# A change to a kernel

A Trainium2 kernel in raw Bass. Each change is traced through the code before it is run; then its result is given, and at the end why.

## The inputs

From the reference program:

~~~python
kernel_name = 'mk_perceiver_d2_seqx_r2_0c2e60'
~~~

The reference program's inputs, by name, type and shape:

~~~text
x: float32 [4, 128, 512]
ctx_1024: float32 [4, 2048, 512]
L0_xattn_Wq: float32 [512, 512]
L0_xattn_bq: float32 [512]
L0_xattn_Wk: float32 [512, 512]
L0_xattn_bk: float32 [512]
L0_xattn_Wv: float32 [512, 512]
L0_xattn_bv: float32 [512]
L0_xattn_Wo: float32 [512, 512]
L0_xattn_bo: float32 [512]
L0_attn_W_in: float32 [2320, 512]
L0_attn_conv_w: float32 [1280, 4]
L0_attn_conv_b: float32 [1280]
L0_attn_dt_bias: float32 [16]
L0_attn_A_log: float32 [16]
L0_attn_D_param: float32 [16]
L0_attn_norm_w: float32 [1024]
L0_attn_W_out: float32 [512, 1024]
L0_ffn_gate_w: float32 [8, 512]
L0_ffn_gate_b: float32 [8]
L0_ffn_expert_bias: float32 [8]
L0_ffn_w1: float32 [8, 512, 2048]
L0_ffn_b1: float32 [8, 2048]
L0_ffn_w2: float32 [8, 2048, 512]
L0_ffn_b2: float32 [8, 512]
L1_xattn_w_q: float32 [512, 512]
L1_xattn_b_q: float32 [512]
L1_xattn_w_kv: float32 [512, 1024]
L1_xattn_b_kv: float32 [1024]
L1_xattn_w_out: float32 [512, 512]
L1_xattn_b_out: float32 [512]
L1_attn_Wq: float32 [512, 512]
L1_attn_bq: float32 [512]
L1_attn_Wk: float32 [512, 512]
L1_attn_bk: float32 [512]
L1_attn_Wv: float32 [512, 512]
L1_attn_bv: float32 [512]
L1_attn_Wo: float32 [512, 512]
L1_attn_bo: float32 [512]
L1_ffn_gate_w: float32 [8, 512]
L1_ffn_w_gate: float32 [8, 256, 512]
L1_ffn_w_up: float32 [8, 256, 512]
L1_ffn_w_down: float32 [8, 512, 256]
~~~

## The kernel

This version passes the check below. Parts that the changes do not touch are left out, as marked.

~~~python
from contextlib import ExitStack
import math
import concourse.bass as bass
from concourse import mybir
F32 = mybir.dt.float32
ALU = mybir.AluOpType
ACT = mybir.ActivationFunctionType
AX = mybir.AxisListType
P = 128
B = 4
T = B * P
D = 512
KD = D // P
Z = 2048
ZB = 512
NZB = Z // ZB
ZC = Z // P
H = 16
DK = D // H
G = H // 4
# ... lines 21 to 27 left out
FQ = FF // 4
# ... lines 29 to 51 left out
class Tiles:
# ... lines 53 to 55 left out
        self.number, self.reader, self.count = {}, {}, {}
# ... lines 57 to 65 left out
    def wait_free(self, pe, key):
        n = self.number[key] - self.banks
        if n >= 0:
            old = self.keys[n]
            pe.wait_ge(self.read[self.reader[old]], self.count[old])
    def wait_ready(self, eng, key):
        eng.wait_ge(self.ready, self.number[key] + 1)
    def wait_read(self, eng, key):
        eng.wait_ge(self.read[self.reader[key]], self.count[key])
    def signal(self, key):
        return self.read[self.reader[key]]
def build(nc, a, out):
    ctx = ExitStack()
    with ctx:
        def sb(name, shape):
            return ctx.enter_context(nc.sbuf_tensor(name, shape, F32))
        def sem(name):
            return ctx.enter_context(nc.semaphore(name))
        F32R = mybir.dt.float32r
        def overlay(name, at, shape, dt=F32):
            size = 4 * math.prod(shape[1:])
            assert at + size <= OVERLAY, name
            return nc.alloc_sbuf_tensor_at(name, shape, dt, offset=overlay_at + at)
        X = sb("X", [P, B, D])
        xn = sb("xn", [P, B, D])
        cols = sb("cols", [P, NCOL])
        bv0 = sb("bv0", [P, D])
        heads_of = sb("heads_of", [P, 4])
        ident = sb("ident", [P, P])
        ramp8 = sb("ramp8", [P, E])
        stats = sb("stats", [P, B, 6])
        mv = sb("mv", [P, B, 2])
        small = sb("small", [P, 8, B])
        gat = sb("gat", [P, 6, B * E])
        topv = sb("topv", [P, 4, B])
# ... lines 101 to 106 stand in the diff
        rinv = sb("rinv", [P, 4, H])
# ... lines 108 to 114 stand in the diff
        sb("fence", [P, (OVERLAY + 32) // 4])
# ... lines 116 to 125 stand in the diff
        wq0 = overlay("wq0", 124 * KB, [P, KD, D])
        probs = overlay("probs", 132 * KB, [P, Z])
# ... lines 128 to 135 stand in the diff
        rows = overlay("rows", 144 * KB, [P, NROW])
        dts = overlay("dts", 171 * KB, [P, 10, B * H])
        causal = overlay("causal", 174 * KB, [P, 4, P])
        upper = overlay("upper", 176 * KB, [P, P])
        later = overlay("later", 177 * KB, [P, P])
        count = overlay("count", 178 * KB, [P, P])
        ones = overlay("ones", 178 * KB + 512, [P, P])
        own = overlay("own", 179 * KB, [P, 8])
        route = overlay("route", 180 * KB, [P, 8, 2 * E])
        rank = overlay("rank", 181 * KB, [P, 2, B, E])
# ... lines 146 to 201 left out
        ps = ctx.enter_context(nc.psum_tensor("ps", [P, 8, 512], F32))
        def col(name, i=0):
            return cols[:, COL[name][0] + i:COL[name][0] + i + 1]
# ... lines 205 to 218 left out
        ctx_loaded = [sem(f"ctx_loaded{j}") for j in range(NZB)]
        ctx_split = sem("ctx_split")
        ctx_summed = sem("ctx_summed")
        w_loaded = sem("w_loaded")
        w_split = sem("w_split")
# ... lines 224 to 238 stand in the diff
        probs_ready = sem("probs_ready")
        turned = sem("turned")
        probsT_read = {"act": sem("probsT_act"), "dve": sem("probsT_dve")}
        pv_done = sem("pv_done")
        norm_step = sem("norm_step")
        o_written = sem("o_written")
# ... lines 245 to 299 left out
        tiles1 = Tiles(s1, plan1)
# ... lines 301 to 334 left out
        QSCALE = 1.0 / math.sqrt(DK)
        NORMS = ["n0", "n1", "n2", "n3", "n4", "n5"]
        def value_tiles(i):
            i = i % H
            return ([i], 1) if i < 8 else ([], 0) if i < 12 else ([2 * i - 24, 2 * i - 23], 0)
        PROLOGUE = NZB + ZC // 2
# ... lines 341 to 346 stand in the diff
        @block.sync
        def _(sp):
            def wait_in_loop(semaphore, value):
                sp.wait_ge(semaphore, value)
                sp.sem_inc(sp_waited, 1)
            sp.dma_start(X[:], a["x"].rearrange("b p d -> p b d")).then_inc(x_loaded, 16)
            sp.dma_start(cols[:], a["cols"]).then_inc(consts_loaded, 16)
            sp.dma_start(bv0[:], a["bv0"]).then_inc(consts_loaded, 16)
            sp.dma_start(wq0[:], a["wq0"]).then_inc(w0_loaded, 16)
# ... lines 356 to 369 stand in the diff
            sp.wait_ge(o_written, B * G + 2)
            sp.dma_start(rows[:], a["rows"]).then_inc(rows_loaded, 16)
            def quarter_loads(e, q):
                sp.dma_start(w1q[q], a["w1"][bass.ds(e, 1), q].rearrange("o p f -> (o p) f"))\
                  .then_inc(w1_loaded[q], 16)
                sp.dma_start(w2q[q], a["w2"][bass.ds(e, 1), q].rearrange("o p k f -> (o p) k f"))\
                  .then_inc(w2_loaded[q], 16)
            sp.wait_ge(gated_ready, B)
            for q in range(4):
                quarter_loads(0, q)
            sp.wait_ge(tiles2.read["dve"], tiles2.count[("mo", B - 1)])
            sp.dma_start(b2, a["b2"]).then_inc(b2_loaded, 16)
            for dst, src in ((ctx_head, "ctx_head"), (wqA, "wqA"), (wkA, "wkA"), (wvA, "wvA"), (woA, "woA")):
                sp.dma_start(dst, a[src]).then_inc(wD_loaded, 16)
# ... lines 384 to 390 left out
            sp.wait_ge(experts_known[0], 1)
            with sp.Fori(E, TILES) as t:
                tile_loads(t, sp.value_load(expert_int[0:1, bass.ds(t - E, 1)], min_val=0, max_val=E - 1))
            sp.wait_ge(h_written, 4 * TILES + 4)
            for dst, src in ((wqB, "wqB"), (wkB, "wkB"), (wvB, "wvB"), (woB, "woB")):
                sp.dma_start(dst, a[src]).then_inc(wE_loaded, 16)
            sp.wait_ge(tiles3.ready, tiles3.number[("o3", B - 1)] + 1)
# ... lines 398 to 405 left out
            sp.wait_ge(experts_known[1], 1)
            for t in range(E, TILES):
                sp.wait_ge(down_done, t + 1)
                small_loads(t % 2, sp.value_load(expert_int[0:1, t - E:t - E + 1], min_val=0, max_val=E - 1))
            for b in range(B):
                sp.wait_ge(out_copied[b % 2], b // 2 + 1)
                sp.dma_start(out[b], X[:, b]).then_inc(stored, 16)
            sp.wait_ge(stored, B * 16)
        @block.gpsimd
        def _(pool):
            def near_diagonal(m, start, keep, fill, pattern, channel, made, count):
                pool.memset(m, start).then_inc(made, 1)
                pool.wait_ge(made, count)
                pool.affine_select(out=m, in_=m, compare_op=keep, fill=fill, base=0, pattern=pattern,
                                   channel_multiplier=channel).then_inc(made, 1)
            near_diagonal(ident[:], 0.0, ALU.not_equal, 1.0, [[-1, P]], 1, consts_made, 1)
            pool.iota(ramp8[:], [[-1, E]], base=E, channel_multiplier=0, allow_small_or_imprecise_dtypes=True)\
                .then_inc(consts_made, 1)
            pool.memset(heads_of[:], 0.0).then_inc(consts_made, 1)
            for r in range(4):
# ... lines 426 to 431 stand in the diff
                pool.wait_ge(ctx_summed, m + 1)
                pool.tensor_tensor(ctx_lo[:, j, k], ctx_raw[:, j, k], ctx_hi[:, j, k].bitcast(F32), ALU.subtract)\
# ... lines 434 to 442 stand in the diff
            near_diagonal(causal[:], 0.0, ALU.is_gt, -MASK, [[0, 4], [-1, P]], 1, masks_made, 5)
            pool.memset(ones[:], 1.0).then_inc(masks_made, 1)
            pool.iota(count[:], [[1, P]], base=0, channel_multiplier=0, allow_small_or_imprecise_dtypes=True)\
                .then_inc(masks_made, 1)
            pool.iota(own[:], [[0, 8]], base=0, channel_multiplier=1, allow_small_or_imprecise_dtypes=True)\
# ... lines 448 to 452 left out
            for b in range(B):
                tiles2.wait_read(pool, ("xt", b, 1))
                pool.tensor_tensor(xD[:, b], xtok[:, b], row("d_param"), ALU.mult).then_inc(xD_ready, 1)
# ... lines 456 to 458 left out
            pool.tensor_copy(ident_r[:], ident[:]).then_inc(mask_rounded, 1)
            for st in ("3", "4"):
                base, first = (0, 0) if st == "3" else (4 * B, 1)
                for n in range(4 * B):
# ... lines 463 to 465 left out
                    pool.tensor_tensor(v, v, scale[:, b % 2, r * 4:(r + 1) * 4].unsqueeze(2).to_broadcast([P, G, P - first]),
                                       ALU.mult).then_inc(sm_scaled, 1)
        @block.scalar
        def _(act):
# ... lines 470 to 480 left out
            def turn_read_one(tiles, st, dst, b):
                tiles.wait_ready(act, (st, "turn", b))
                act.activation(dst[:, :, b * P:(b + 1) * P],
                               ps[:, tiles.bank((st, "turn", b))].rearrange("p (k t) -> p k t", k=KD),
                               ACT.Copy).then_inc(tiles.read["act"], 1)
            std(0)
            act.wait_ge(w_loaded, 16)
            for n in range(2):
# ... lines 489 to 508 stand in the diff
                for c in range(2):
                    act.activation(probs[:, c * 1024:(c + 1) * 1024],
                                   ps[:, 2 * c:2 * c + 2].rearrange("p a z -> p (a z)"), ACT.Exp,
                                   bias=negmax[:, i % 2, 0:1], accum_out=rsum[:, (i // 4) % 2, i % 4, c:c + 1])\
                       .then_inc(probs_ready, 1)
            def probs_read(s, q):
                act.wait_ge(turned, 4 * s + (q + 1 + 4))
                act.activation(probsT[:, q], ps[:, 4].rearrange("p (c q) -> p c q", c=4), ACT.Copy)\
                   .then_inc(probsT_read["act"], 1)
            def context_rounded(batch, n):
                j, k = n // 2, slice(n % 2 * 2, n % 2 * 2 + 2)
# ... lines 520 to 552 stand in the diff
            act.wait_ge(pad_zero, 1)
            preb = pre.rearrange("p m (b t) -> p m b t", b=B)
# ... lines 555 to 559 left out
            for m in range(CB):
                tiles2.wait_ready(act, ("xbc", m))
                act.activation(preb[:, m, :, TAPS - 1:], ps[:, tiles2.bank(("xbc", m))].rearrange("p (b t) -> p b t", b=B),
                               ACT.Copy).then_inc(tiles2.read["act"], 1)
# ... lines 564 to 579 left out
            for b in range(B):
                for f in range(2):
                    tiles2.wait_ready(act, ("xt", b, f))
                    act.activation(xtok[:, b, f * 512:(f + 1) * 512], ps[:, tiles2.bank(("xt", b, f))],
                                   ACT.Copy).then_inc(tiles2.read["act"], 1)
# ... lines 585 to 593 left out
            act.sem_inc(sq_ready, 1)
            act.wait_ge(dt_in, 3)
            act.activation(small[:, 6], small[:, 5], ACT.Sqrt).then_inc(sq_ready, 1)
            for b in range(B):
                for f in range(2):
                    tiles2.wait_ready(act, ("gturn", b, f))
                    act.activation(gT[:, 4 * f:4 * f + 4, b * P:(b + 1) * P],
                                   ps[:, tiles2.bank(("gturn", b, f))].rearrange("p (k t) -> p k t", k=4),
                                   ACT.Copy).then_inc(tiles2.read["act"], 1)
# ... lines 603 to 605 left out
            act.activation(onehotT, ps[0:E, tiles2.bank("oneT")], ACT.Copy).then_inc(tiles2.read["act"], 1)
# ... lines 607 to 610 left out
            with act.Fori(0, TILES) as t:
                for q in range(4):
                    act.wait_ge(h_quarter, t * 4 + q + 1)
                    act.wait_ge(quarter_done, t * 4 + q + 3)
                    for m in range(4):
                        ins = act.activation(hT[q % 2][:, m], ps[:, q % 2, m * P:(m + 1) * P], ACT.Relu,
                                             bias=w1q[q][:, KD * FQ + m:KD * FQ + m + 1])
# ... lines 618 to 622 left out
            def small_attention(st, norm, kbias, wait_w):
                std(norm)
                turn_read(tiles3, "n" + st, xnT)
                for m in range(G):
                    tiles3.wait_ready(act, ("k" + st, m))
                    act.activation(kT[:, m], ps[:, tiles3.bank(("k" + st, m))], ACT.Identity,
                                   bias=col(kbias, m)).then_inc(tiles3.read["act"], 1)
# ... lines 630 to 690 left out
        def _(dve):
# ... lines 692 to 705 left out
            def layernorm(n, with_stats=True):
# ... lines 707 to 715 left out
                dve.tensor_scalar(small[:, 0], mv[:, :, 1], EPS, None, ALU.add).then_inc(var_ready[n], 1)
                dve.wait_ge(std_ready[n], 1)
                rsqrt(small[:, 0], small[:, 1], small[:, 2])
                for b in range(B):
                    dve.tensor_scalar(xn[:, b], X[:, b], mv[:, b, 0:1], small[:, 1, b:b + 1],
                                      ALU.subtract, ALU.mult).then_inc(xn_ready[n], 1)
# ... lines 722 to 738 left out
            for n in range(2):
                dve.wait_ge(w_hi_made, n + 1)
                dve.tensor_tensor(w_lo[:, n], w_raw[:, n], w_hi[:, n].bitcast(F32), ALU.subtract).then_inc(w_split, 1)
            dve.wait_ge(consts_loaded, 32)
            def context_sum(batch, n):
                j, k = n // 2, slice(n % 2 * 2, n % 2 * 2 + 2)
                dve.wait_ge(ctx_loaded[j], batch * 16 + 16)
                dst = csum_blk[:, j, k] if isinstance(batch, int) else \
                    csum_blk[:, bass.ds(batch * NZB + j, 1), k].rearrange("p o k -> p (o k)")
                dve.tensor_reduce(dst, ctx_raw[:, j, k], AX.X, ALU.add).then_inc(ctx_summed, 1)
            for n in range(2 * NZB):
                context_sum(0, n)
            for m in range(G):
                tiles1.wait_ready(dve, ("q0", m))
                dve.tensor_scalar(xn[:, :, m * P:(m + 1) * P],
# ... lines 754 to 796 stand in the diff
                    ins = dve.tensor_reduce(negmax[:, i % 2, 1 + c:2 + c], ps[:, 2 * c:2 * c + 2], AX.XY, ALU.max)
                ins.then_inc(max_part, 1)
                dve.wait_ge(max_part, s + 1)
                dve.tensor_scalar(negmax[:, i % 2, 0:1], negmax[:, i % 2, 1:2], negmax[:, i % 2, 2:3], -1.0,
                                  ALU.max, ALU.mult).then_inc(max_ready, 1)
            def probs_read(s, q):
# ... lines 803 to 857 stand in the diff
            layernorm(1, with_stats=False)
            preb = pre.rearrange("p m (b t) -> p m b t", b=B)
            def silu(m):
                dve.wait_ge(conv_sig, m + 1)
                dve.tensor_tensor(conv[:, m], conv[:, m], sig[:, m % 4], ALU.mult).then_inc(conv_ready, 1)
            for m in range(CB):
                cm = conv[:, m].rearrange("p (b t) -> p b t", b=B)
                tiles2.wait_read(dve, ("xbc", m))
                step(dve.tensor_scalar(cm, preb[:, m, :, 0:P], col("conv_w", m * TAPS), col("conv_b", m),
# ... lines 867 to 876 left out
            for b in range(B):
                tiles2.wait_ready(dve, ("dt", b))
                dve.tensor_tensor(dts[:, 0, b * H:(b + 1) * H], ps[:, tiles2.bank(("dt", b)), 0:H],
                                  row("dt_bias"), ALU.add).then_inc(tiles2.read["dve"], 1)
# ... lines 881 to 884 left out
            dve.tensor_scalar(dts[:, 3], dts[:, 2], 1.0, None, ALU.add).then_inc(dt_in, 1)
# ... lines 886 to 899 left out
            for n, (b, f) in enumerate([(b, f) for b in range(B) for f in range(2)]):
                dve.wait_ge(z_sig, n + 1)
                dve.tensor_tensor(zsil[:, b, f * 512:(f + 1) * 512], ps[:, tiles2.bank(("z", b, f))],
                                  sig[:, n % 4], ALU.mult).then_inc(tiles2.read["dve"], 1)
            def segments(n):
# ... lines 905 to 908 left out
                dve.tensor_tensor(seg[:, n % 4].rearrange("p (h j) -> p h j", h=4),
                                  later[:].unsqueeze(1).to_broadcast([P, 4, P]),
                                  dts[:, 9, o:o + 4].unsqueeze(2).to_broadcast([P, 4, P]),
                                  ALU.mult).then_inc(seg_ready, 1)
# ... lines 913 to 1057 left out
            def small_attention(st, norm, qbias, vbias, obias):
# ... lines 1059 to 1085 left out
                def factors(b):
                    some, t, u = (sums[:, b % 2, i] for i in range(3))
                    first = pr[b % 2].rearrange("p r (g z) -> p (r g) z", g=G)[:, :, 0]
# ... lines 1089 to 1110 left out
            dve.sem_inc(choice_ready, 1)
# ... lines 1112 to 1134 left out
        def _(pe):
# ... lines 1136 to 1149 left out
            def by_token(tiles, key, xT, b, w, lo, hi, chunks=KD):
                tiles.wait_free(pe, key)
                for k in range(chunks):
# ... lines 1153 to 1159 stand in the diff
            pe.sem_inc(probsT_read["dve"], 1)
            pe.sem_inc(o_written, 2)
            pe.sem_inc(quarter_done, NW)
            pe.sem_inc(h_written, 4)
            for l in range(2):
                pe.sem_inc(y_written[l], 1)
                pe.sem_inc(combined[l], 1)
            pe.sem_inc(down_done, 2)
            pe.sem_inc(hu_ready, 1)
            pe.wait_ge(consts_made, 8)
            turn(tiles1, "n0", xn, lambda b: pe.wait_ge(xn_ready[0], b + 1))
            tiles1.wait_read(pe, ("n0", "turn", B - 1))
            pe.wait_ge(w0_loaded, 16)
            for m in range(G):
                by_channel(tiles1, ("q0", m), wq0, m, xnT0)
            tiles1.wait_read(pe, ("q0", G - 1))
            def three(out, a_hi, a_lo, b_hi, b_lo, first, last):
# ... lines 1177 to 1196 stand in the diff
                    for k in range(KD):
# ... lines 1198 to 1217 stand in the diff
                pe.wait_ge(probs_ready, 2 * s + (q // 2 + 3))
                pe.wait_ge(probsT_read[READER[q % 2]], 2 * s + (q // 2 + 1))
                for c in range(4 * q, 4 * q + 4):
                    ins = pe.transpose(ps[:, 4 + q % 2, (c % 4) * P:(c % 4 + 1) * P],
                                       probs[:, c * P:(c + 1) * P], ident[:])
                ins.then_inc(turned, 1)
            def values(s, i, n, q):
                g, r = (i // 4) % G, i % 4
# ... lines 1226 to 1276 stand in the diff
            for b in range(B):
                by_token(tiles2, ("o0", b), xnT, b, wo0, 0, D)
            turn(tiles2, "n1", xn, lambda b: pe.wait_ge(xn_ready[1], b + 1))
# ... lines 1280 to 1283 left out
            for b in range(B):
                by_token(tiles2, ("dt", b), xnT, b, w_zdt, DI, DI + H)
# ... lines 1286 to 1366 left out
            def combine(l, t):
                pe.wait_ge(y_written[l], t + 2)
                pe.wait_ge(put_ready[l], t + 1)
                for b in range(B):
                    for y in (y_hi, y_lo):
                        ins = pe.matmul(ps[:, 4 + b], put[:, b * P:(b + 1) * P], y[:], start=False, stop=False,
                                        skip_group_check=True)
# ... lines 1374 to 1382 left out
            def project(t, q):
# ... lines 1384 to 1408 left out
            def small_attention(st, norm, wq, wk, wv, wo, kvT):
# ... lines 1410 to 1428 left out
                def scores(b):
# ... lines 1430 to 1449 left out
                def values(b):
                    key = ("pv" + st, b)
                    if b == 0:
                        tiles3.wait_read(pe, ("v" + st, B - 1))
                    tiles3.wait_read(pe, ("t" + st, b, 3))
                    tiles3.wait_free(pe, key)
                    for g in range(G):
                        for r in range(4):
                            h = 4 * g + r
                            ins = pe.matmul(ps[r * DK:(r + 1) * DK, tiles3.bank(key), g * P:(g + 1) * P],
                                            vt[:, b, h * DK:(h + 1) * DK], prT[:, r, g * P:(g + 1) * P],
                                            start=True, stop=True)
                    ins.then_inc(tiles3.ready, 1)
# ... lines 1463 to 1518 left out
def kernel(**inputs):
# ... lines 1520 to 1525 left out
    ctx = v["ctx_1024"]
# ... lines 1527 to 1570 left out
~~~

## The check

Each version is built for the chip and then run in the instruction-level simulator with its race detector on. The run must end, and the outputs must be finite and agree with the reference within bounds. A version can fail by a data race, a semaphore race, a deadlock, NaN or inf, wrong values, a read of memory that it has not written, or a refusal by the build. The simulator fills memory that was never written with NaN and refuses most reads of bytes that still belong to an earlier tile. The race detector takes semaphore waits and drains, with what follows from them, as order. Queue order serves between TensorE's matmuls and transposes, except in the row-tile case below; on another engine it does not order a compute instruction's write after an earlier compute instruction's read, whatever the distance. It also counts as data races, when nothing orders them, two engines on one PSUM bank and 32-partition quadrant, reads included; two matmuls from different row tiles of one tiling mode into one bank and quadrant; and two Pool instructions in which different Q7 cores both read or both write the same 16 partitions, the cores being counted from each operand's start partition. A wait on an engine's compute instruction covers its earlier compute instructions. Most reads of SBUF or PSUM bytes last written under another tensor's name are refused, padding included.

## Change 1, to the kernel above

~~~diff
--- before.py
+++ after.py
@@ -101,6 +101,8 @@
         onehot = sb("onehot", [P, B, E])
         csum_blk = sb("csum_blk", [P, B * NZB, KD])
         csum = sb("csum", [P, KD, B])
+        fold = sb("fold", [P, DK])
+        OT = sb("OT", [P, P])
         negmax = sb("negmax", [P, 2, 4])
         rsum = sb("rsum", [P, 2, 4, 2])
         osum = sb("osum", [P, 3, 4])
@@ -108,7 +110,6 @@
         row_max = sb("row_max", [P, 2, 4, 4])
         sums = sb("sums", [P, 2, 3, H])
         scale = sb("scale", [P, 2, H])
-        q_rounded = ctx.enter_context(nc.sbuf_tensor("q_rounded", [P, P], F32R))
         KB = 1024
         OVERLAY = 184 * KB
         overlay_at = -(-nc.sbuf_base // 32) * 32
@@ -116,10 +117,8 @@
         ctx_raw = overlay("ctx_raw", 36 * KB, [P, NZB, KD, ZB])
         ctx_hi = overlay("ctx_hi", 4 * KB, [P, NZB, KD, ZB], F32R)
         ctx_lo = overlay("ctx_lo", 36 * KB, [P, NZB, KD, ZB], F32R)
-        K_hi = overlay("K_hi", 0, [P, ZB], F32R)
-        K_lo = overlay("K_lo", 2 * KB, [P, ZB], F32R)
-        K_pair = [[overlay(f"K_pair{n}{m}", (68 + 16 * n + 8 * m) * KB, [P, Z], F32R) for m in range(2)]
-                  for n in range(2)]
+        K_tile = [overlay(f"K_tile{n}", 2 * n * KB, [P, ZB]) for n in range(2)]
+        K_rows = [overlay(f"K_rows{n}", (68 + 8 * n) * KB, [P, 4, ZB]) for n in range(2)]
         w_raw = overlay("w_raw", 84 * KB, [P, 2, KD, D])
         V = [overlay(f"V{n}", (100 + 16 * n) * KB, [P, ZC, 2 * P]) for n in range(2)]
         xnT0 = overlay("xnT0", 116 * KB, [P, KD, T])
@@ -128,8 +127,7 @@
         probsT = overlay("probsT", 140 * KB, [P, 4, 4, P])
         w_hi = overlay("w_hi", 148 * KB, [P, 2, KD, D], F32R)
         w_lo = overlay("w_lo", 164 * KB, [P, 2, KD, D], F32R)
-        q_hi = overlay("q_hi", 180 * KB, [P, 4, P], F32R)
-        q_lo = overlay("q_lo", 182 * KB, [P, 4, P], F32R)
+        q_rows = [overlay(f"q_rows{n}", (180 + 2 * n) * KB, [P, 4, P]) for n in range(2)]
         ARENA = 136 * 256
         arena = overlay("arena", 0, [P, ARENA])
         xnT = overlay("xnT", 136 * KB, [P, KD, T])
@@ -224,15 +222,16 @@
         masks_made = sem("masks_made")
         pool_step = sem("pool_step")
         q_ready = sem("q_ready")
-        q_hi_made = sem("q_hi_made")
-        q_zeroed = sem("q_zeroed")
-        k_hi_paired = sem("k_hi_paired")
-        k_lo_paired = sem("k_lo_paired")
+        q_copied = sem("q_copied")
+        k_moved = [sem(f"k_moved{j}") for j in range(NZB)]
         w_hi_made = sem("w_hi_made")
         ctx_hi_made = sem("ctx_hi_made")
         kv_tile = sem("kv_tile")
-        kv_hi = sem("kv_hi")
-        kv_read = sem("kv_read")
+        k_read = sem("k_read")
+        v_read = sem("v_read")
+        fold_made = sem("fold_made")
+        ot_read = sem("ot_read")
+        folded = sem("folded")
         scores_ready = sem("scores_ready")
         max_part = sem("max_part")
         max_ready = sem("max_ready")
@@ -341,6 +340,8 @@
         def tiles_before(i):
             return sum(1 + len(value_tiles(n)[0]) for n in range(i))
         assert tiles_before(H) == 2 * H
+        def values_before(i):
+            return sum(len(value_tiles(n)[0]) for n in range(i))
         def kv_bank(tile):
             return tile % 8 if isinstance(tile, int) and tile < PROLOGUE else 7
         block = ctx.enter_context(nc.Block())
@@ -356,14 +357,28 @@
             sp.dma_start(w_raw[:], a["w_kv0"]).then_inc(w_loaded, 16)
             for j in range(NZB):
                 sp.dma_start(ctx_raw[:, j], a["ctxT"][0, j]).then_inc(ctx_loaded[j], 16)
+            def move_k(k, g, j):
+                wait_in_loop(k_read, k + 1)
+                for r in range(4):
+                    sp.dma_start(K_rows[g % 2][j * DK:(j + 1) * DK, r], K_tile[j % 2][r * DK:(r + 1) * DK])\
+                      .then_inc(k_moved[j], 16)
+            for j in range(NZB):
+                move_k(j, 0, j)
+            for i in range(2):
+                move_k(NZB + i, 1, i)
             with sp.Fori(0, B - 1) as b:
-                for j in range(NZB):
-                    wait_in_loop(kv_tile, b * 2 * H + (PROLOGUE + tiles_before(8 + j) + 1))
-                    sp.dma_start(ctx_raw[:, j], a["ctxT"][bass.ds(b + 1, 1), j].rearrange("o p k z -> (o p) k z"))\
-                      .then_inc(ctx_loaded[j], 16)
+                for i in range(2, H + 2):
+                    move_k(b * H + (NZB + i), (i // 4 + 1) % G, i % 4)
+                    if 8 <= i < 8 + NZB:
+                        j = i - 8
+                        wait_in_loop(kv_tile, b * 2 * H + (PROLOGUE + tiles_before(i) + 1))
+                        sp.dma_start(ctx_raw[:, j], a["ctxT"][bass.ds(b + 1, 1), j].rearrange("o p k z -> (o p) k z"))\
+                          .then_inc(ctx_loaded[j], 16)
+            for i in range(2, H - G):
+                move_k((B - 1) * H + NZB + i, i // 4 + 1, i % 4)
             sp.wait_ge(kv_tile, PROLOGUE + 2 * H * B - 12)
-            sp.wait_ge(k_hi_paired, B * G * NZB)
-            sp.wait_ge(k_lo_paired, B * G * NZB)
+            for j in range(NZB):
+                sp.wait_ge(k_moved[j], 64 * B * G)
             sp.dma_start(wo0, a["wo0"]).then_inc(wo0_loaded, 16)
             for dst, src in ((w_xbc, "w_xbc"), (w_zdt, "w_zdt"), (w_out, "w_out")):
                 sp.dma_start(dst, a[src]).then_inc(wB_loaded, 16)
@@ -426,6 +441,23 @@
                 pool.wait_ge(consts_made, 4 + r)
                 pool.memset(heads_of[r * DK:(r + 1) * DK, r:r + 1], 1.0).then_inc(consts_made, 1)
             pool.wait_ge(consts_made, 8)
+            for r in range(1, 4):
+                first = ident[:, 0:DK] if r == 1 else fold[:]
+                pool.tensor_tensor(fold[:], first, ident[:, r * DK:(r + 1) * DK], ALU.add).then_inc(fold_made, 1)
+                pool.wait_ge(fold_made, r)
+            def queries(n, batch, g, splits):
+                if not (isinstance(n, int) and n < 2):
+                    pool.wait_ge(scores_ready, n * 8 - 8)
+                pool.wait_ge(ctx_split, splits)
+                for r in range(4):
+                    d = slice(r * DK, (r + 1) * DK)
+                    own = xn[d, batch, g * P:(g + 1) * P] if isinstance(batch, int) else \
+                        xn[d, bass.ds(batch, 1), g * P:(g + 1) * P].rearrange("p o t -> p (o t)")
+                    for j in range(NZB):
+                        ins = pool.tensor_copy(q_rows[g % 2][j * DK:(j + 1) * DK, r], own)
+                    ins.then_inc(q_copied, 1)
+                    pool.wait_ge(q_copied, n * 4 + (r + 1))
+                pool.sem_inc(q_ready, 1)
             def split_context(m, n):
                 j, k = n // 2, slice(n % 2 * 2, n % 2 * 2 + 2)
                 pool.wait_ge(ctx_hi_made, m + 1)
@@ -434,9 +466,19 @@
                     .then_inc(ctx_split, 1)
             for n in range(2 * NZB):
                 split_context(n, n)
+            for m in range(G):
+                tiles1.wait_read(pool, ("q0", m))
+            queries(0, 0, 0, 2 * NZB)
+            queries(1, 0, 1, 2 * NZB)
             with pool.Fori(0, B - 1) as b:
-                for n in range(2 * NZB):
-                    split_context(b * 2 * NZB + (2 * NZB + n), n)
+                queries(b * G + 2, b, 2, b * 2 * NZB + 2 * NZB)
+                queries(b * G + 3, b, 3, b * 2 * NZB + 2 * NZB)
+                for half in range(2):
+                    for n in range(half * NZB, (half + 1) * NZB):
+                        split_context(b * 2 * NZB + (2 * NZB + n), n)
+                    queries(b * G + (G + half), b + 1, half, b * 2 * NZB + (2 * NZB + (half + 1) * NZB))
+            queries((B - 1) * G + 2, B - 1, 2, B * 2 * NZB)
+            queries((B - 1) * G + 3, B - 1, 3, B * 2 * NZB)
             pool.wait_ge(o_written, B * G + 2)
             near_diagonal(upper[:], 1.0, ALU.is_ge, 0.0, [[1, P]], -1, masks_made, 1)
             near_diagonal(later[:], 1.0, ALU.is_gt, 0.0, [[-1, P]], 1, masks_made, 3)
@@ -489,20 +531,17 @@
                 act.activation(w_hi[:, n], w_raw[:, n], ACT.Copy).then_inc(w_hi_made, 1)
             turn_read(tiles1, "n0", xnT0)
             act.wait_ge(consts_loaded, 32)
-            def k_rounded(k, tile, g, j):
+            def k_tile(n, tile, g, j):
                 act.wait_ge(kv_tile, tile + 1)
-                if not (isinstance(k, int) and k == 0):
-                    act.wait_ge(k_hi_paired, k)
-                    if isinstance(tile, int) and tile < PROLOGUE:
-                        act.wait_ge(kv_read, tile - 1)
-                act.activation(K_hi[:], ps[:, kv_bank(tile)], ACT.Identity, bias=col("bk0", g)).then_inc(kv_hi, 1)
-            def k_hi_pairs(k, g, j):
-                act.wait_ge(kv_hi, k + 1)
-                for r in range(4):
-                    at = r % 2 * 2 * DK
-                    ins = act.activation(K_pair[g % 2][r // 2][at:at + DK, j * ZB:(j + 1) * ZB],
-                                         K_hi[r * DK:(r + 1) * DK].bitcast(F32), ACT.Copy)
-                ins.then_inc(k_hi_paired, 1)
+                if j >= 2:
+                    act.wait_ge(k_moved[j - 2], n * 64 + 64)
+                elif not (isinstance(n, int) and n == 0):
+                    act.wait_ge(k_moved[j + 2], n * 64)
+                act.activation(K_tile[j % 2][:], ps[:, kv_bank(tile)], ACT.Identity, bias=col("bk0", g))\
+                   .then_inc(k_read, 1)
+            def partial_output(s):
+                act.wait_ge(pv_done, s + 1)
+                act.activation(OT[:], ps[:, 6, 2 * P:3 * P], ACT.Copy).then_inc(ot_read, 1)
             def exps(s, i):
                 act.wait_ge(max_ready, s + 1)
                 act.wait_ge(turned, 4 * s + 4)
@@ -520,33 +559,33 @@
                 act.wait_ge(ctx_loaded[j], batch * 16 + 16)
                 act.activation(ctx_hi[:, j, k], ctx_raw[:, j, k], ACT.Copy)\
                    .then_inc(ctx_hi_made, 1)
-            def head(s, i, tile, b=None, before=True, scores=True, project=True, more_context=True):
+            def head(s, i, tile, b=None, before=True, partial=True, scores=True, project=True, more_context=True):
+                if partial:
+                    partial_output(s - 2)
                 if before:
                     probs_read(s - 1, 0)
                 if project:
-                    k_rounded(s + NZB, tile, (i // 4 + 1) % G, i % 4)
+                    k_tile(b * G + (i // 4 + 1), tile, (i // 4 + 1) % G, i % 4)
                 if more_context and 10 <= i <= 13:
                     context_rounded(b + 1, 2 * (i - 10) + 1)
                 if before:
                     probs_read(s - 1, 2)
                 if scores:
                     exps(s, i)
-                if project:
-                    k_hi_pairs(s + NZB, (i // 4 + 1) % G, i % 4)
                 if more_context and 9 <= i <= 12:
                     context_rounded(b + 1, 2 * (i - 9))
             for n in range(2 * NZB):
                 context_rounded(0, n)
             for j in range(NZB):
-                k_rounded(j, 3 * j, 0, j)
-                k_hi_pairs(j, 0, j)
-            head(0, 0, PROLOGUE, before=False, more_context=False)
+                k_tile(0, 3 * j, 0, j)
+            head(0, 0, PROLOGUE, 0, before=False, partial=False, more_context=False)
+            head(1, 1, PROLOGUE + tiles_before(1), 0, partial=False, more_context=False)
             with act.Fori(0, B - 1) as b:
-                for i in range(1, H + 1):
+                for i in range(2, H + 2):
                     head(b * H + i, i, b * 2 * H + (PROLOGUE + tiles_before(i)), b)
-            for i in range(1, H + 1):
-                head((B - 1) * H + i, i, (B - 1) * 2 * H + PROLOGUE + tiles_before(i), scores=i < H, project=i < H - G,
-                     more_context=False)
+            for i in range(2, H + 2):
+                head((B - 1) * H + i, i, (B - 1) * 2 * H + PROLOGUE + tiles_before(i), B - 1, before=i <= H, scores=i < H,
+                     project=i < H - G, more_context=False)
             turn_read(tiles2, "a0", xnT)
             std(1)
             turn_read(tiles2, "n1", xnT)
@@ -754,43 +793,11 @@
                                   ps[:, tiles1.bank(("q0", m))].rearrange("p (b t) -> p b t", b=B), col("bq0", m), QSCALE,
                                   ALU.add, ALU.mult).then_inc(tiles1.read["dve"], 1)
             tiles1.wait_read(dve, ("q0", G - 1))
-            for v in (q_hi, q_lo):
-                ins = dve.tensor_scalar(v[:], ident[:].unsqueeze(1).to_broadcast([P, 4, P]), 0.0, None, ALU.mult)
-            ins.then_inc(q_zeroed, 1)
-            dve.wait_ge(q_zeroed, 1)
-            def k_rest(k, tile, g, j):
-                dve.wait_ge(kv_hi, k + 1)
-                if not (isinstance(k, int) and k == 0):
-                    dve.wait_ge(k_lo_paired, k)
-                dve.scalar_tensor_tensor(K_lo[:], ps[:, kv_bank(tile)], col("bk0", g), K_hi[:].bitcast(F32),
-                                         ALU.add, ALU.subtract).then_inc(kv_read, 1)
-            def k_lo_pairs(tile, g, j):
-                dve.wait_ge(kv_read, tile + 2)
-                for r in range(4):
-                    at = (r % 2 * 2 + 1) * DK
-                    ins = dve.tensor_copy(K_pair[g % 2][r // 2][at:at + DK, j * ZB:(j + 1) * ZB],
-                                          K_lo[r * DK:(r + 1) * DK].bitcast(F32))
-                ins.then_inc(k_lo_paired, 1)
-            def queries(n, batch, g):
-                def q(r0, r1):
-                    return xn[r0:r1, batch, g * P:(g + 1) * P] if isinstance(batch, int) else \
-                        xn[r0:r1, bass.ds(batch, 1), g * P:(g + 1) * P].rearrange("p o t -> p (o t)")
-                if not (isinstance(n, int) and n == 0):
-                    dve.wait_ge(q_ready, n)
-                dve.tensor_copy(q_rounded[:], q(0, P)).then_inc(q_hi_made, 1)
-                dve.wait_ge(q_hi_made, n + 1)
-                for r in range(4):
-                    own, rounded = q(r * DK, (r + 1) * DK), q_rounded[r * DK:(r + 1) * DK].bitcast(F32)
-                    at = r % 2 * 2 * DK
-                    for m in range(2):
-                        dve.tensor_copy(q_hi[at + m * DK:at + (m + 1) * DK, r], rounded)
-                    ins = dve.tensor_tensor(q_lo[at:at + DK, r], own, rounded, ALU.subtract)
-                ins.then_inc(q_ready, 1)
-            def v_read(tile, v, pair):
+            def v_tile(tile, v, pair):
                 dve.wait_ge(kv_tile, tile + 1)
                 dve.tensor_tensor(V[pair][:, 2 * v:2 * v + 2], ps[:, kv_bank(tile)].rearrange("p (c d) -> p c d", c=2),
                                   bv0[:, pair * 2 * P:(pair + 1) * 2 * P].unsqueeze(1).to_broadcast([P, 2, 2 * P]),
-                                  ALU.add).then_inc(kv_read, 1)
+                                  ALU.add).then_inc(v_read, 1)
             def maxima(s, i):
                 for c in range(2):
                     dve.wait_ge(scores_ready, 2 * s + c + 1)
@@ -803,55 +810,50 @@
                 dve.wait_ge(turned, 4 * s + (q + 1 + 4))
                 dve.tensor_copy(probsT[:, q], ps[:, 5].rearrange("p (c q) -> p c q", c=4))\
                    .then_inc(probsT_read["dve"], 1)
-            def group_output(n, g, batch):
+            def row_factors(n, g):
                 def own(ins, k):
                     ins.then_inc(norm_step, 1)
                     dve.wait_ge(norm_step, n * 3 + k)
-                dve.wait_ge(pv_done, n * 4 + 4)
                 own(dve.tensor_tensor(osum[:, 0], rsum[:, g % 2, :, 0], rsum[:, g % 2, :, 1], ALU.add), 1)
                 own(dve.tensor_scalar(osum[:, 1], osum[:, 0], 1e-10, None, ALU.add), 2)
                 own(dve.reciprocal(osum[:, 2], osum[:, 1]), 3)
+            def group_output(n, g, batch):
+                dve.wait_ge(folded, n * 4 + 4)
                 dst = xn[:, batch, g * P:(g + 1) * P] if isinstance(batch, int) else \
                     xn[:, bass.ds(batch, 1), g * P:(g + 1) * P].rearrange("p o t -> p (o t)")
                 dve.tensor_tensor(dst.rearrange("p (h d) -> p h d", h=4),
                                   ps[:, 6, g % 2 * P:(g % 2 + 1) * P].rearrange("p (h d) -> p h d", h=4),
                                   osum[:, 2].unsqueeze(2).to_broadcast([P, 4, DK]), ALU.mult).then_inc(o_written, 1)
-            def head(s, i, tile, b=None, before=True, scores=True, project=True, values=True, more_context=True):
+            def head(s, i, tile, b=None, before=True, partial=True, scores=True, project=True, values=True,
+                     more_context=True):
+                if partial and i % 4 == 1:
+                    group_output(b * G + (i // 4 - 1), i // 4 - 1, b)
                 if scores:
                     maxima(s, i)
                 if before:
                     probs_read(s - 1, 1)
-                if i % 4 == 3 and (i < H - 1 or more_context):
-                    g = (i + 1) // 4
-                    queries(b * G + g, b + g // G, g % G)
-                if project:
-                    k_rest(s + NZB, tile, (i // 4 + 1) % G, i % 4)
                 if more_context and 10 <= i <= 13:
                     context_sum(b + 1, 2 * (i - 10) + 1)
                 if before:
                     probs_read(s - 1, 3)
-                if project:
-                    k_lo_pairs(tile, (i // 4 + 1) % G, i % 4)
                 if more_context and 9 <= i <= 12:
                     context_sum(b + 1, 2 * (i - 9))
+                if before and i % 4 == 0:
+                    row_factors(b * G + (i // 4 - 1), i // 4 - 1)
                 if values:
                     for k, v in enumerate(value_tiles(i)[0]):
-                        v_read(tile + (1 + k), v, value_tiles(i)[1])
-                if before and i % 4 == 0:
-                    group_output(b * G + (i // 4 - 1), i // 4 - 1, b)
-            queries(0, 0, 0)
+                        v_tile(tile + (1 + k if project else k), v, value_tiles(i)[1])
             for j in range(NZB):
-                k_rest(j, 3 * j, 0, j)
-                k_lo_pairs(3 * j, 0, j)
-                v_read(3 * j + 1, 2 * j, 0)
-                v_read(3 * j + 2, 2 * j + 1, 0)
-            head(0, 0, PROLOGUE, before=False, more_context=False)
+                v_tile(3 * j + 1, 2 * j, 0)
+                v_tile(3 * j + 2, 2 * j + 1, 0)
+            head(0, 0, PROLOGUE, before=False, partial=False, more_context=False)
+            head(1, 1, PROLOGUE + tiles_before(1), partial=False, more_context=False)
             with dve.Fori(0, B - 1) as b:
-                for i in range(1, H + 1):
+                for i in range(2, H + 2):
                     head(b * H + i, i, b * 2 * H + (PROLOGUE + tiles_before(i)), b)
-            for i in range(1, H + 1):
-                head((B - 1) * H + i, i, (B - 1) * 2 * H + PROLOGUE + tiles_before(i), B - 1, scores=i < H,
-                     project=i < H - G, values=i < 8, more_context=False)
+            for i in range(2, H + 2):
+                head((B - 1) * H + i, i, (B - 1) * 2 * H + PROLOGUE + tiles_before(i), B - 1, before=i <= H,
+                     scores=i < H, project=i < H - G, values=i < 8, more_context=False)
             dve.wait_ge(rows_loaded, 16)
             dve.wait_ge(masks_made, 9)
             add_output(tiles2, "o0", "bo0")
@@ -1153,7 +1155,6 @@
                     ins = pe.matmul(ps[:, tiles.bank(key), 0:hi - lo], xT[:, k, b * P:(b + 1) * P], w[:, k, lo:hi],
                                     start=(k == 0), stop=(k == chunks - 1))
                 ins.then_inc(tiles.ready, 1)
-            pe.sem_inc(kv_read, 1)
             pe.sem_inc(probs_ready, 2)
             pe.sem_inc(turned, 4)
             pe.sem_inc(probsT_read["act"], 1)
@@ -1177,20 +1178,16 @@
                 pe.matmul(out, a_hi, b_hi, start=first, stop=False)
                 pe.matmul(out, a_hi, b_lo, start=False, stop=False)
                 return pe.matmul(out, a_lo, b_hi, start=False, stop=last)
-            def wait_bank(tile):
-                if not isinstance(tile, int) or tile >= PROLOGUE:
-                    pe.wait_ge(kv_read, tile + 1)
-                elif tile >= 8:
-                    pe.wait_ge(kv_read, tile - 6)
+            def wait_v(count):
+                if not (isinstance(count, int) and count == 0):
+                    pe.wait_ge(v_read, count)
             def project_k(tile, g, j):
-                wait_bank(tile)
                 o = slice(g * P, (g + 1) * P)
                 for k in range(KD):
                     ins = three(ps[:, kv_bank(tile)], w_hi[:, 0, k, o], w_lo[:, 0, k, o], ctx_hi[:, j, k], ctx_lo[:, j, k],
                                 k == 0, k == KD - 1)
                 ins.then_inc(kv_tile, 1)
             def project_v(tile, v, pair):
-                wait_bank(tile)
                 w = slice(pair * 2 * P, (pair + 1) * 2 * P)
                 for c in range(2):
                     j, o = v // 2, slice((2 * (v % 2) + c) * P, (2 * (v % 2) + c + 1) * P)
@@ -1198,20 +1195,17 @@
                         ins = three(ps[:, kv_bank(tile), c * 2 * P:(c + 1) * 2 * P], ctx_hi[:, j, k, o], ctx_lo[:, j, k, o],
                                     w_hi[:, 1, k, w], w_lo[:, 1, k, w], k == 0, k == KD - 1)
                 ins.then_inc(kv_tile, 1)
-            def scores_of(s, i, n, tile):
+            def scores_of(s, i, n):
                 g, r = (i // 4) % G, i % 4
                 if r == 0:
                     pe.wait_ge(q_ready, n + 1)
-                    pe.wait_ge(kv_read, tile + 1)
                 for c in range(2):
                     pe.wait_ge(probs_ready, 2 * s + c + 1)
                     for z in range(2 * c, 2 * c + 2):
-                        o = slice(z * ZB, (z + 1) * ZB)
+                        d = slice(z * DK, (z + 1) * DK)
                         if r == 0:
-                            pe.wait_ge(k_hi_paired, n * NZB + (z + 1))
-                            pe.wait_ge(k_lo_paired, n * NZB + (z + 1))
-                        pe.matmul(ps[:, z], q_hi[:, r], K_pair[g % 2][r // 2][:, o], start=True, stop=False)
-                        ins = pe.matmul(ps[:, z], q_lo[:, r], K_pair[g % 2][r // 2][:, o], start=False, stop=True)
+                            pe.wait_ge(k_moved[z], n * 64 + 64)
+                        ins = pe.matmul(ps[:, z], q_rows[g % 2][d, r], K_rows[g % 2][d, r], start=True, stop=True)
                     ins.then_inc(scores_ready, 1)
             READER = ("act", "dve")
             def turn_probs(s, q):
@@ -1226,51 +1220,79 @@
                 pe.wait_ge(probsT_read[READER[q % 2]], 2 * s + (q // 2 + 2))
                 if q == 0 and r == 0:
                     pe.wait_ge(o_written, n + 2)
-                at, d = g % 2 * P + r * DK, g % 2 * P + r * DK
-                for c in range(4 * q, 4 * q + 4):
-                    ins = pe.matmul(ps[:, 6, at:at + DK], probsT[:, q, c % 4], V[g // 2][:, c, d:d + DK],
-                                    start=(c == 0), stop=(c == ZC - 1))
+                at, d = 2 * P, g % 2 * P + r * DK
+                for c in range(4):
+                    ins = pe.matmul(ps[c * DK:(c + 1) * DK, 6, at:at + P], V[g // 2][:, 4 * q + c, d:d + DK],
+                                    probsT[:, q, c], start=(q == 0), stop=(q == 3), skip_group_check=True)
                 if q == 3:
                     ins.then_inc(pv_done, 1)
-            def head(s, i, n, tile, before=True, scores=True, project=True, more_values=True):
+            def fold_output(s, i):
+                g, r = (i // 4) % G, i % 4
+                pe.wait_ge(ot_read, s + 1)
+                at = g % 2 * P + r * DK
+                pe.matmul(ps[:, 6, at:at + DK], OT[:], fold[:], start=True, stop=True, skip_group_check=True)\
+                  .then_inc(folded, 1)
+            def head(s, i, n, tile, v0, before=True, partial=True, scores=True, project=True, more_values=True):
                 vt, pair = value_tiles(i)
                 vt = vt if more_values else []
+                last_was_v = len(value_tiles(i - 1)[0]) > 0 if i > 0 else True
                 if scores:
-                    scores_of(s, i, n + i // 4, tile)
+                    scores_of(s, i, n + i // 4)
                 if before:
                     turn_probs(s - 1, 0)
                     turn_probs(s - 1, 1)
+                if partial:
+                    fold_output(s - 2, i - 2)
                 if project:
                     if i % H >= 12:
                         pe.wait_ge(ctx_split, n * 2 + (2 * NZB + 2 * (i % H - 12) + 2))
+                    if last_was_v:
+                        wait_v(v0)
+                    else:
+                        pe.wait_ge(k_read, s + NZB)
                     project_k(tile, (i // 4 + 1) % G, i % 4)
                 if before:
-                    m = n + (i - 1) // 4
-                    values(s - 1, i - 1, m, 0)
+                    values(s - 1, i - 1, n + (i - 1) // 4, 0)
                     turn_probs(s - 1, 2)
-                    values(s - 1, i - 1, m, 1)
+                    values(s - 1, i - 1, n + (i - 1) // 4, 1)
                     turn_probs(s - 1, 3)
                 if vt:
+                    pe.wait_ge(k_read, s + (NZB + 1))
                     project_v(tile + 1, vt[0], pair)
                 if before:
-                    values(s - 1, i - 1, m, 2)
+                    values(s - 1, i - 1, n + (i - 1) // 4, 2)
                 if len(vt) > 1:
+                    wait_v(v0 + 1)
                     project_v(tile + 2, vt[1], pair)
                 if before:
-                    values(s - 1, i - 1, m, 3)
+                    values(s - 1, i - 1, n + (i - 1) // 4, 3)
+            pe.wait_ge(w_split, 2)
             for j in range(NZB):
                 pe.wait_ge(ctx_split, 2 * j + 2)
-                pe.wait_ge(w_split, 2)
+                if j == 3:
+                    wait_v(1)
                 project_k(3 * j, 0, j)
+                if j == 2:
+                    pe.wait_ge(k_read, 1)
+                if j == 3:
+                    wait_v(2)
                 project_v(3 * j + 1, 2 * j, 0)
+                if j == 3:
+                    pe.wait_ge(k_read, 2)
                 project_v(3 * j + 2, 2 * j + 1, 0)
-            head(0, 0, 0, PROLOGUE, before=False)
+            pe.wait_ge(k_read, NZB)
+            pe.wait_ge(fold_made, 3)
+            wait_v(ZC // 2)
+            head(0, 0, 0, PROLOGUE, ZC // 2, before=False, partial=False)
+            head(1, 1, 0, PROLOGUE + tiles_before(1), ZC // 2 + values_before(1), partial=False)
             with pe.Fori(0, B - 1) as b:
-                for i in range(1, H + 1):
-                    head(b * H + i, i, b * G, b * 2 * H + (PROLOGUE + tiles_before(i)))
-            for i in range(1, H + 1):
-                head((B - 1) * H + i, i, (B - 1) * G, (B - 1) * 2 * H + PROLOGUE + tiles_before(i), scores=i < H,
-                     project=i < H - G, more_values=i < 8)
+                for i in range(2, H + 2):
+                    head(b * H + i, i, b * G, b * 2 * H + (PROLOGUE + tiles_before(i)),
+                         b * H + (ZC // 2 + values_before(i)))
+            for i in range(2, H + 2):
+                head((B - 1) * H + i, i, (B - 1) * G, (B - 1) * 2 * H + PROLOGUE + tiles_before(i),
+                     (B - 1) * H + ZC // 2 + values_before(i), before=i <= H, scores=i < H, project=i < H - G,
+                     more_values=i < 8)
             turn(tiles2, "a0", xn, lambda b: pe.wait_ge(o_written, B * G + 2))
             tiles2.wait_read(pe, ("a0", "turn", B - 1))
             pe.wait_ge(wo0_loaded, 16)
~~~

### Trace

1. The hunks, in order.
 - SBUF: adds `fold` [P,32] and `OT` [P,P]; drops `q_rounded`.
 - Overlays: `K_tile[n]` at 0 and 2 KB, `K_rows[n]` at 68 and 76 KB, `q_rows[n]` at 180 and 182 KB, replacing the K_hi, K_lo, K_pair, q_hi and q_lo forms.
 - Semaphores: adds `q_copied`, four `k_moved`, `k_read`, `v_read`, `fold_made`, `ot_read`, `folded`; removes six.
 - SP: `move_k` DMAs, interleaved with the context loads.
 - Pool: builds `fold`; `queries` fills `q_rows`, interleaved with the splits.
 - ACT: `k_tile`, `partial_output`; heads peeled at 0 and 1.
 - DVE: K and query work removed; `row_factors` and `group_output` split.
 - PE: row-tiled scores, column-tiled values, `fold_output`, new bank waits.

2. Space and overlap. `K_rows` is 4·512·4 = 8 KB each, 68–84 KB. `ctx_raw`/`ctx_lo` end at 68 KB and `w_raw` starts at 84 KB. `K_tile` ends at 4 KB, where `ctx_hi` starts. `q_rows` occupies 180–184 KB, inside OVERLAY. Named SBUF grows by 128 bytes per partition.

3. Score layout. `move_k` sends `K_tile[j%2][r*32..]` to `K_rows[g%2][j*32.., r]`, and Pool copies q head r to `q_rows[j*32.., r]`. The matmul for z takes partitions 32z..32z+31 of both and writes bank z: 128 tokens by 512 context columns. That is the right product. Do different row tiles meet in one bank? Row tile z writes bank z only. The Trainium skill's TensorE page has matmuls complete in program order, so the increment on the second z covers the first.

4. K hand-off. Move k waits for `k_read` ≥ k+1. The prologue gives k=0..5, the first loop trip i=2..17 gives 6..21, and the last batch i=2..11 gives 54..63. Total 64, so each `k_moved[j]` ends at 16·64 = 1024 = `64 * B * G`. K_tile reuse: group n, j=2 waits `k_moved[0]` ≥ 64n+64; j=0 waits `k_moved[2]` ≥ 64n, the preceding group. Both are full counts, as the DMA page of the Trainium skill demands. Could a later group's increments fill an earlier wait? PE head 4n waits on all four `k_moved` before it projects group n+1, and ACT's j=0 wait on `k_moved[2]` precedes its own j=2 tile. No such fill exists. Overwriting `K_rows[(n+1)%2]` follows project_k of head 4n, behind every score of group n−1.

5. Query buffer. `queries(n)` waits `scores_ready` ≥ 8n−8, the last score of group n−2. The four copies per r all start at 32-partition boundaries, so by the stated counting the same core has each 16-partition block. Do full-height splits race with them? `ctx_split` is waited first: 8 at n=0, then 8b+8 at group 2, 8b+12 and 8b+16 inside the trip, equal to all splits issued. `q_copied` is waited after every r. The neighbours are ordered, and `q_ready` rises only afterwards. The first read of xn follows the `q0` waits.

6. Could this order deadlock? Before its splits Pool waits for scores through head 7. PE heads 12 and 13 need 2 and 4 new splits, issued before `queries(4b+4)`, which needs scores through head 11. Heads 14 and 15 need 6 and 8, issued before `queries(4b+5)`, which needs head 15's scores; head 15 scores before its project wait. Context load j follows head 8+j's K tile on SP, while ACT and DVE first use it in head 9+j. No cycle.

7. Prologue banks. Tile 8 reuses bank 0 (K tile 0): `k_read` 1. Tile 9 reuses bank 1: `wait_v(1)`. Tile 10 reuses bank 2: `wait_v(2)`. Tile 11 reuses bank 3 (second K): `k_read` 2. Before head 0, `k_read` 4 and `v_read` 8 free everything.

8. Bank 7 in the heads. Head 0 waits v=8. Head 1 has v0=9, after head 0's V. Head 12 follows a head without V, so it waits `k_read` ≥ s+4, which is K of head s−1. The first V waits `k_read` ≥ s+5, the second v0+1. V per batch is 8+8=16, matching `b * H`. In the last batch projections stop at i=11 and DVE values at i=7.

9. V contents. V[1] chunks 0,1 are rewritten at head 16 after values(15, q=0), which reads them, in PE order. At head 8 `wait_v(v0)` covers the eight pair-1 tiles before group 2's values; head 16 does so for V[0]. In the last batch head 8 still projects, so that wait remains.

10. Values and fold arithmetic. Each c writes quadrant c of bank 6, columns 256–383, with start at q=0 and stop at q=3. The PSUM page of the Trainium skill says a first matmul clears bits per bank and written quadrant, so the four starts do not disturb each other. Does `fold_output`'s start clear an open sum? It stands after values(s−2,3) and before values(s−1,0), so no group is open. `fold` sums ident's four 32-column blocks, hence fold[32c+d,d]=1, and OT.T @ fold sums the four partials into token rows. PE waits `fold_made` 3 before use. Earlier folded columns keep their data.

11. Bank 6 between engines. ACT reads after `pv_done` ≥ s+1; PE writes again only after `ot_read`. At i%4==1 DVE waits `folded` 4n+4: head 4n+5 folds s−2=4n+3, exactly the fourth. Values of the next group, r=0 q=0, wait `o_written` for that group's write (initial 2). Neither ACT nor PE can meet the DVE read. OT's rewrite follows `pv_done`, which follows the older fold read in PE order.

12. `row_factors` at i%4==0 comes after probs_read(s−1,3), whose `turned` count implies all exps of the group. Rewriting `osum[:,2]` against group_output's read: PE waited `o_written` in head 4m+1, and DVE's later `scores_ready` wait carries that back. Rsum's reuse two groups later follows `max_ready`.

13. Cross-engine cycle at i%4==1: DVE waits folded; PE needs scores, turns 0 and 1 of s−1, and `ot_read`. ACT's partial output is first in its head and needs only the previous head's values. Those turns need exps(s−1) and DVE reads from head s−1. It moves. Final head i=17: only the partial output, fold and group output run; `pv_done` reaches 64 and `o_written` 18.

14. Tail loads. SP waits `kv_tile` 128 (12+128−12) and all `k_moved`. The destinations of `wo0` and the rest are in lines left out; the K_rows bytes still being read lie inside the old K_pair range, and K_tile and the context bytes are covered by these waits.

15. Weighing. No printed line leaves an access open. The riskiest new access is the fold's and the values' shared use of bank 6 with two readers, closed by `pe.wait_ge(ot_read, s + 1)` and `pe.wait_ge(o_written, n + 2)`. The residual risk is in the row-tiled scores and unseen lines. The forecast is a pass.

Verdict before the run: it passes the check (chance of passing: 82 in 100).

### Result

The version passed the check.

## Why change 1 passed

A near version failed with a data race:

~~~text
RaceCondition: Serialization hazard (Pool instruction with Q7 core 2 writing SBUF partitions 32-47 then Pool instruction with Q7 core 0 writing SBUF partitions 32-47): the earlier instruction is Pool instruction #24 and engine Pool is only synchronized with Pool instructions through #16 when the current instruction issues; two Q7 cores both reading, or both writing, the same 16 SBUF partitions at the same time can corrupt data and hang the Pool engine (seen on trn2 hardware). Make the Pool engine wait for the earlier instruction's completion before it issues the current one.
Earlier instruction:
[cut]
~~~

From that version to this one (the hunks that bear on the fault; 16 others are left out):

~~~diff
--- before.py
+++ after.py
@@ -223,5 +223,6 @@
         pool_step = sem("pool_step")
         q_ready = sem("q_ready")
-        k_moved = sem("k_moved")
+        q_copied = sem("q_copied")
+        k_moved = [sem(f"k_moved{j}") for j in range(NZB)]
         w_hi_made = sem("w_hi_made")
         ctx_hi_made = sem("ctx_hi_made")
@@ -444,7 +446,8 @@
                 pool.tensor_tensor(fold[:], first, ident[:, r * DK:(r + 1) * DK], ALU.add).then_inc(fold_made, 1)
                 pool.wait_ge(fold_made, r)
-            def queries(n, batch, g):
+            def queries(n, batch, g, splits):
                 if not (isinstance(n, int) and n < 2):
                     pool.wait_ge(scores_ready, n * 8 - 8)
+                pool.wait_ge(ctx_split, splits)
                 for r in range(4):
                     d = slice(r * DK, (r + 1) * DK)
@@ -453,5 +456,7 @@
                     for j in range(NZB):
                         ins = pool.tensor_copy(q_rows[g % 2][j * DK:(j + 1) * DK, r], own)
-                ins.then_inc(q_ready, 1)
+                    ins.then_inc(q_copied, 1)
+                    pool.wait_ge(q_copied, n * 4 + (r + 1))
+                pool.sem_inc(q_ready, 1)
             def split_context(m, n):
                 j, k = n // 2, slice(n % 2 * 2, n % 2 * 2 + 2)
@@ -464,15 +469,15 @@
             for m in range(G):
                 tiles1.wait_read(pool, ("q0", m))
-            queries(0, 0, 0)
-            queries(1, 0, 1)
+            queries(0, 0, 0, 2 * NZB)
+            queries(1, 0, 1, 2 * NZB)
             with pool.Fori(0, B - 1) as b:
-                queries(b * G + 2, b, 2)
-                queries(b * G + 3, b, 3)
+                queries(b * G + 2, b, 2, b * 2 * NZB + 2 * NZB)
+                queries(b * G + 3, b, 3, b * 2 * NZB + 2 * NZB)
                 for half in range(2):
                     for n in range(half * NZB, (half + 1) * NZB):
                         split_context(b * 2 * NZB + (2 * NZB + n), n)
-                    queries(b * G + (G + half), b + 1, half)
-            queries((B - 1) * G + 2, B - 1, 2)
-            queries((B - 1) * G + 3, B - 1, 3)
+                    queries(b * G + (G + half), b + 1, half, b * 2 * NZB + (2 * NZB + (half + 1) * NZB))
+            queries((B - 1) * G + 2, B - 1, 2, B * 2 * NZB)
+            queries((B - 1) * G + 3, B - 1, 3, B * 2 * NZB)
             pool.wait_ge(o_written, B * G + 2)
             near_diagonal(upper[:], 1.0, ALU.is_ge, 0.0, [[1, P]], -1, masks_made, 1)
~~~

Most exposed was Pool's hand-over between full-height splits and the 32-partition copies of `queries`. The rule, given by the check's text and the message, is that Q7 cores are counted from the operand's start partition, and two cores may not both write the same 16 partitions unordered. `split_context` writes `ctx_lo` from partition 0, so core 2 writes 32-47. The copy with j=1 writes `q_rows[g % 2][32:64, r]`, so core 0 writes 32-47. Different buffers do not matter.

The near version had no `ctx_split` wait inside `queries`. Its message names core 2 and then core 0 writing 32-47, with Pool synchronized only through #16 and the earlier instruction at #24. That gap of eight fits the eight prologue splits; the pair is likely the last split and a j=1 copy of `queries(0, 0, 0)`, as the instruction text is cut.

This version has `pool.wait_ge(ctx_split, splits)`, with 8 before the first two calls, 8b+8, 8b+12 and 8b+16 in the loop, and 32 at the end: each time every split issued so far. The opposite direction, copies before splits, is closed by `pool.wait_ge(q_copied, n * 4 + (r + 1))`. The near version lacked that wait too, but its message reports only the first direction, so no run shown tests this one alone.

On a chip. No chip run of this version is shown, and a pass in the simulator leaves that open.

The trace in hindsight. The forecast was right. Step 5 decided it: it asked whether "full-height splits race with them", and closed it with the `ctx_split` counts 8, 8b+8, 8b+12 and 8b+16 and with the `q_copied` waits, all of which recount correctly. Step 14 rests partly on destinations in lines left out; the pass shows that the checker found nothing there. The pass also settles, in the simulator, the residual doubt of step 15 about the row-tiled scores. Step 15 called bank 6 the riskiest access, while the near version broke at the Pool hand-over that step 5 had closed.

To carry over. When Pool copies at 32-partition offsets are placed beside full-height Pool instructions, count the Q7 cores from each operand's start partition and find a completion wait in both directions, even where the buffers differ.
